# A change to a kernel

A Trainium2 kernel in raw Bass for eight cores. Each change is traced through the code before it is run; then its result is given, and at the end why.

## The inputs

From the reference program:

~~~python
kernel_name = 'mk_decoder_postln_d2_seqx_r4_b2f7f0'
~~~

The reference program's inputs, by name, type and shape, before any split over the cores:

~~~text
x: float32 [2, 1024, 256]
ctx_1024: float32 [2, 77, 256]
fside_1x16xSxS2_0: float32 [1, 16, 1024, 77]
mask_Bx1xSxS2_ik1: int32 [2, 1, 1024, 77]
L0_attn_gamma_h: float32 [256]
L0_attn_wq_h: float32 [256, 512]
L0_attn_wkv_h: float32 [256, 1024]
L0_attn_wo_h: float32 [512, 256]
L0_attn_ln_g: float32 [256]
L0_attn_ln_b: float32 [256]
L0_attn_wqkv_l: float32 [256, 1536]
L0_attn_wo_l: float32 [512, 256]
L0_attn_rt_q: float32 [256]
L0_attn_rt_kv: float32 [256]
L0_xattn_Wq: float32 [256, 256]
L0_xattn_bq: float32 [256]
L0_xattn_Wk: float32 [256, 256]
L0_xattn_bk: float32 [256]
L0_xattn_Wv: float32 [256, 256]
L0_xattn_bv: float32 [256]
L0_xattn_Wo: float32 [256, 256]
L0_ffn_fast_b: float32 [16, 16]
L0_ffn_w_fc: float32 [1024, 256]
L0_ffn_w_proj: float32 [256, 1024]
L0_ffn_u: float32 [1024, 16]
L0_ffn_v: float32 [16, 256]
L0_ffn_gate: float32 []
L1_attn_qkv_w: float32 [768, 256]
L1_attn_temperature: float32 [16, 1, 1]
L1_attn_proj_w: float32 [256, 256]
L1_attn_proj_b: float32 [256]
L1_xattn_w_out: float32 [256, 256]
L1_ffn_v_first: float32 [4, 512, 256]
L1_ffn_capital_shares: float32 [3]
L1_ffn_ln1_w: float32 [256]
L1_ffn_ln1_b: float32 [256]
L1_ffn_ln2_w: float32 [256]
L1_ffn_ln2_b: float32 [256]
L1_ffn_Wr: float32 [256, 256]
L1_ffn_Wv: float32 [256, 256]
L1_ffn_Wo: float32 [256, 256]
L1_ffn_Ws: float32 [256, 256]
L1_ffn_K_rwkv: float32 [2, 256, 1024]
L1_ffn_V_rwkv: float32 [2, 1024, 256]
L1_ffn_conf_rwkv: float32 [2, 256]
L1_ffn_W1: float32 [256, 256]
L1_ffn_W2: float32 [256, 256]
L1_ffn_W3: float32 [256, 256]
L1_ffn_conf_trans: float32 [256]
L1_ffn_w_diff: float32 [256]
L1_ffn_W_aff: float32 [256, 3]
L1_ffn_W_bridge: float32 [256, 256]
~~~

## The kernel

This version passes the check below. Parts that the changes do not touch are left out, as marked.

~~~python
from contextlib import ExitStack
import concourse.bass as bass
from concourse import mybir
F32 = mybir.dt.float32
FR = mybir.dt.float32r
BF16 = mybir.dt.bfloat16
I32 = mybir.dt.int32
ALU = mybir.AluOpType
ACT = mybir.ActivationFunctionType
AXX = mybir.AxisListType.X
P = 128
B, N, D = 2, 1024, 256
T = N // P
U = T // 2
DC = D // P
NC = 512
NH = N // NC
CORES = 8
CPB = CORES // B
NO = N // CPB
TO = NO // P
PAD = 64
NP = N + 2 * PAD
H0, DH = 8, 64
PAIRS = H0 * DH // P
NSEL = 256
KEYS = 256
H, DK = 16, 16
WIN = 64
S2 = 77
HG = 4
HID = 1024
HT = HID // P
RANK = 16
COMB = 6
ROWS = COMB * DK + 1
WP = PAIRS * (T + 2)
LEAD = 6
COMPARE_AFTER = (6, 10)
HIGH_AFTER = 26
EXPERT = ("Wr", "Wv", "Wo", "Ws", "W1", "W2", "W3")
NEG = -1.0e30
EPS = 1.0e-5
FIRST_CONSTS = 4
MASK_CONSTS = 10
CONSTS = 22
ONCE = 10
class Ring:
    def __init__(self, name, banks, full, free):
        self.name, self.banks, self.full, self.free = name, banks, full, free
    def bank(self, k):
        return self.banks[k % len(self.banks)]
def decoder(nc, a, out):
    ctx = ExitStack()
    with ctx:
        def sb(name, cols, dt=F32, parts=P):
            return ctx.enter_context(nc.sbuf_tensor(name, [parts] + list(cols), dt))
        def sem(name):
            return ctx.enter_context(nc.semaphore(name))
        X = sb("X", [T, D])
        with ExitStack() as space:
            OHT = space.enter_context(nc.sbuf_tensor("OHT", [P, NSEL // P, N], FR))
        XN = sb("XN", [T, D])
        XT = sb("XT", [2, DC, NP], FR)
        XO = sb("XO", [TO, D])
        XOT = sb("XOT", [DC, NO])
# ... lines 67 to 72 left out
        ctxT = sb("ctxT", [DC, S2])
        ctxV = sb("ctxV", [D], parts=S2)
# ... lines 75 to 81 left out
        headm = sb("headm", [8])
# ... lines 83 to 88 left out
        gatew = sb("gatew", [DC, 8])
        bvb = sb("bvb", [D], parts=S2)
        nhalf = sb("nhalf", [32])
        st = sb("st", [T, 6])
# ... lines 93 to 111 left out
        def overlay(name, off, cols):
            with ExitStack() as space:
                if off:
                    space.enter_context(nc.sbuf_tensor(f"before_{name}", [P, off], F32))
                return space.enter_context(nc.sbuf_tensor(name, [P] + list(cols), FR))
        XS = overlay("XS", 0, [2, T, D])
        OH = overlay("OH", 4096, [4, 2, NSEL])
# ... lines 119 to 128 left out
        SQ = overlay("SQ", 0, [NH, 2, HT, NC])
        wkv1P = overlay("wkv1P", 24576, [2, DC, 2 * D])
        R = sb("R", [34816])
        def r(off, *dims, parts=P):
            n = 1
            for d in dims:
                n *= d
            v = R[0:parts, off:off + n]
            if len(dims) == 2:
                return v.rearrange("p (a b) -> p a b", a=dims[0])
            if len(dims) == 3:
                return v.rearrange("p (a b c) -> p a b c", a=dims[0], b=dims[1])
            if len(dims) == 4:
                return v.rearrange("p (a b c d) -> p a b c d", a=dims[0], b=dims[1], c=dims[2])
            return v
        wqkv = r(0, DC, 3 * 512)
        E = r(0, 2, H0, KEYS)
        Srow = r(4096, 2, N)
        junk = R[:, 31232:33280].bitcast(BF16).rearrange("p (i n) -> p i n", i=4)
        PT = r(4096, 3, 4, P)
# ... lines 149 to 162 left out
        def hk(p):
            return r(12288 + 512 * p if p < 2 else 5632 + 512 * (p - 2), 2, KEYS)
# ... lines 165 to 169 left out
        sc1, hi1, lo1, hi2, lo2 = r(10240, HID), r(11264, HID), r(12288, HID), r(20736, D), r(20992, D)
        lr_v, lr_p, lr_fb, lr_u = r(26016, D, parts=RANK), r(26272, D, parts=RANK), r(26528, RANK, parts=RANK), r(26624, HID, parts=RANK)
        maskI = R[0:S2, 4096:5120].bitcast(I32)
        maskN = r(5120, N, parts=S2)
        oTx = r(15360, DC, N)
        AT = r(31744, 6, NC, parts=S2)
        hr = r(26624, 4, NC)
        sqf = r(28672, 2, NC)
        Y = r(29696, 2, D)
        KT = R[:, 0:8192].bitcast(BF16).rearrange("p (h n) -> p h n", h=H)
        QT = R[:, 8192:8192 + H * NO // 2].bitcast(BF16).rearrange("p (h n) -> p h n", h=H)
        V32 = r(16384, T, H, 32)
        Pb = r(20480, 4, 4, NO)
        QS = R[:, 20480:20480 + 776 * 4].bitcast(BF16).rearrange("p (r s h c) -> p r s h c", r=2, s=2, h=H)
        qkn = r(23584, 512)
        OTp = r(24576, 4, NO)
        OS = r(28672, NO)
        RC = r(29184, NO)
        r1 = r(29696, 512)
        qrest = r(30208, 512)
        junkf = r(30720, 2, D)
        wqkv1 = r(31232, DC, 3 * D)
        projp = r(32768, 4, D)
        kblk1 = r(0, DC, 8, S2)
        vpad1 = r(1232, H, 32, parts=S2)
        w_out = r(1744, DC, D)
        biasb = r(8192, TO, H, S2)
        SC = r(2256, TO, H, S2)
        PTx = r(11888, 2, H, P, parts=S2)
        oT1 = r(28672, DC, NO)
        XP = r(29696, TO, D)
        w7 = r(16384, 7, DC, D)
        Krw = r(20480, 2, DC, HID)
        Vrw = r(24576, 2, HT, D)
        SG = r(8192, DC, NO)
        G = r(9216, DC, NO)
        ST = r(10240, DC, NO)
        TT = r(11264, DC, NO)
        SS2 = r(12288, DC, NO)
        He = r(0, 2, HT, NO)
        PS = ctx.enter_context(nc.psum_tensor("PS", [P, 8, 512], F32))
        bk = [PS[:, i, :] for i in range(8)]
        def ring(name, banks):
            return Ring(name, banks, sem(f"{name}_full"), sem(f"{name}_free"))
        A = ring("act_bank", [bk[i] for i in (0, 1, 2, 3)])
        V = ring("dve_bank", [bk[i] for i in (4, 5, 6, 7)])
        SR = ring("score_bank", [bk[i] for i in (4, 5, 6, 7)])
        TR = ring("probT_bank", [bk[i] for i in (1, 2)])
        OR = ring("wout_bank", [bk[i] for i in (0, 3)])
        S1 = ring("self_bank", [PS[:, 2 * i:2 * i + 2, :] for i in range(3)])
        O1 = ring("sout_bank", [bk[6]])
        R1 = ring("den_bank", [bk[7]])
        ld_xT = sem("ld_xT")
        ld_wqkv = sem("ld_wqkv")
# ... lines 224 to 228 left out
        ld_wout = sem("ld_wout")
# ... lines 230 to 254 left out
        sqh_ready = sem("sqh_ready")
# ... lines 256 to 266 left out
        v_zero = sem("v_zero")
        vpad1_zero = sem("vpad1_zero")
        mask_ready = sem("mask_ready")
        masked = sem("masked")
        sq_ready = sem("sq_ready")
# ... lines 272 to 274 left out
        ot_ready = sem("ot_ready")
        kv1_ready = sem("kv1_ready")
        mx_ready = sem("mx_ready")
        sc_shift = sem("sc_shift")
# ... lines 279 to 289 left out
        marks = {}
# ... lines 291 to 301 left out
            def __init__(self, e):
                self.e, self.n, self.k = e, {}, 0
            def step(self):
                self.k += 1
                return 1
            def steps(self):
                return self.k
            def job(self, q):
                return self.n.get(q.name, 0)
            def bank(self, q):
                return q.bank(self.job(q) - 1)
            def take(self, q):
                self.n[q.name] = self.job(q) + 1
                return self.job(q)
            def claim(self, q):
                self.n[q.name] = self.job(q) + 1
                return self.job(q) > len(q.banks)
            def space(self, q):
                return self.job(q) - len(q.banks)
            def total(self, q, k=None):
                return self.job(q) if k is None else k
        def part(i, w, s, step=1, n=1):
            v = QS[:, i, w, :, 0:96].rearrange("p h (s d) -> p h s d", d=DK)
            return v[:, :, s] if n == 1 else v[:, :, s:s + step * (n - 1) + 1:step]
        def rep(v, n):
            return v.unsqueeze(2).to_broadcast([P, H, n, DK])
        def heads(buf, i):
            return buf[:, D * i:D * i + D].rearrange("p (h d) -> p h d", h=H)
        @block.tensor
        def _(pe):
# ... lines 332 to 335 left out
            def accumulate(dst, pairs, first=True, last=True):
                for i, (lhsT, rhs) in enumerate(pairs):
                    ins = mm(dst, lhsT, rhs, start=(first and i == 0), stop=(last and i == len(pairs) - 1))
                return ins
            def split3(wide, moving):
                return [(wide(0), moving(0)), (wide(0), moving(1)), (wide(1), moving(0))]
            def turn(u, src, q=V):
                xn[0] += 1
                pe.wait_ge(xn_ready, xn[0])
                if g.claim(q):
                    pe.wait_ge(q.free, g.space(q))
                s = g.bank(q)
                for c in range(DC):
                    for j in range(2):
                        ins = pe.transpose(s[:, 256 * c + P * j:256 * c + P * j + P],
                                           src[:, 2 * u + j, P * c:P * c + P], ident[:])
                ins.then_inc(q.full, 1)
                mark("turn", q)
            def await_turned():
                pe.wait_ge(V.free, g.total(V, marks["turn"][-1]))
            def turn_own(src):
                if g.claim(A):
                    pe.wait_ge(A.free, g.space(A))
                s = g.bank(A)
                for c in range(DC):
                    for j in range(TO):
                        ins = pe.transpose(s[:, NO * c + P * j:NO * c + P * j + P], src[:, j, P * c:P * c + P], ident[:])
                ins.then_inc(A.full, 1)
            def xo(c, t):
                return XOT[:, c, P * t:P * t + P]
            def xt(i, c, t):
                return XT[:, i, c, PAD + P * t:PAD + P * t + P]
            def xh(i, c, n):
                return XT[:, i, c, PAD + NC * n:PAD + NC * n + NC]
            def project(w, rhs):
                return [pair for c in range(DC) for pair in split3(lambda i: w(i, c), lambda i: rhs(i, c))]
            def mark(name, q):
                marks.setdefault(name, []).append(g.job(q))
            def routes(k):
                for n in range(NH):
                    if g.claim(A):
                        pe.wait_ge(A.free, g.space(A))
                    accumulate(g.bank(A), [(rtb[:, k, c], xT0[:, c, NC * n:NC * n + NC]) for c in range(DC)]).then_inc(A.full, 1)
                mark("srow", A)
# ... lines 380 to 473 left out
            def probs(k):
                i, p = k // PAIRS, k % PAIRS
                pe.wait_ge(e_norm, (k + 1))
                if g.claim(TR):
                    pe.wait_ge(TR.free, g.space(TR))
                s = g.bank(TR)
                for e in range(2):
                    for c in range(2):
                        ins = pe.transpose(s[:, P * (2 * e + c):P * (2 * e + c) + P],
                                           E[:, i % 2, 2 * p + e, P * c:P * c + P], ident[:])
                ins.then_inc(TR.full, 1)
# ... lines 485 to 498 left out
            def project_context():
                pe.wait_ge(SR.free, WP)
                pe.wait_ge(ld_once, 16 * ONCE)
                pe.wait_ge(ld_ctx, 32)
                if g.claim(V):
                    pe.wait_ge(V.free, g.space(V))
                s = g.bank(V)
                for m in range(DC):
                    accumulate(s[:, P * m:P * m + S2], [(xw[:, 1, c, P * m:P * m + P], ctxT[:, c]) for c in range(DC)])
                accumulate(s[0:S2, 256:512], [(ctxT[:, c], xw[:, 2, c]) for c in range(DC)]).then_inc(V.full, 1)
            wbank = [None]
            for k in range(-LEAD, WP + 1):
# ... lines 511 to 528 left out
            for u in range(U):
                if u == 2:
# ... lines 531 to 538 left out
                    mm(g.bank(V)[0:RANK, 0:D], lr_fb, lr_v, start=True, stop=True).then_inc(V.full, 1)
                    mark("lr", V)
                if u == 3:
                    pe.wait_ge(abs_sum, 2)
# ... lines 543 to 559 left out
                ins.then_inc(V.full, 1)
            mark("l0", V)
            turn(1, X)
            pe.wait_ge(V.free, g.total(V, marks["lr"][0]))
            for c in range(DC):
                for n in range(NH):
                    if g.claim(A):
                        pe.wait_ge(A.free, g.space(A))
                    mm(g.bank(A), lr_p[:, P * c:P * c + P], lr_u[:, NC * n:NC * n + NC], start=True, stop=True).then_inc(A.full, 1)
            mark("lowrank", A)
            pe.wait_ge(xw0_split, 1)
            for n in range(NH):
                await_turned()
                for m in range(DC):
# ... lines 574 to 579 left out
                    accumulate(s, project(lambda i, c: xw0[:, i, c, P * m:P * m + P], lambda i, c: xh(i, c, n))).then_inc(V.full, 1)
                    mark("q", V)
            pe.wait_ge(kb_split, 1)
            slot = [None]
            mark("silu", A)
            def silu_scores(k):
                n, h = k // H, k % H
                if g.claim(A):
                    pe.wait_ge(A.free, g.space(A))
                s = g.bank(A)
                accumulate(s[0:S2], split3(lambda i: kbP[:, i, h // 8, h % 8],
                                           lambda i: (qH, qL)[i][:, h // 8, NC * n:NC * n + NC])).then_inc(A.full, 1)
            def silu_out(k):
                h = k % H
                if k % 8 == 0:
                    if g.claim(V):
                        pe.wait_ge(V.free, g.space(V))
                    slot[0] = g.bank(V)
                pe.wait_ge(masked, (k + 1))
                j = 32 * ((h % 8) // 2)
                ins = mm(slot[0][j:j + 32, :], vpad0[:, h], AT[:, k % 6], start=(h % 2 == 0), stop=(h % 2 == 1))
                if k % 8 == 7:
                    ins.then_inc(V.full, 1)
            for k in range(NH * H + 4):
                if k < NH * H:
                    silu_scores(k)
                if k >= 4:
                    silu_out(k - 4)
            mark("xout", V)
            pe.wait_ge(V.free, g.total(V))
            for u in range(U):
# ... lines 611 to 621 left out
            for n in range(NH):
                await_turned()
                for m in range(HT):
                    if n == 0 and m == 2:
                        turn(2, X)
                        turn(3, X)
                    if g.claim(A):
                        pe.wait_ge(A.free, g.space(A))
                    s = g.bank(A)
                    accumulate(s, project(lambda i, c: W1P[:, i, c, P * m:P * m + P], lambda i, c: xh(i, c, n))).then_inc(A.full, 1)
                    mark("relu", A)
            own_turned = []
            for u in range(U):
                if u == U - 1:
                    turn(0, X)
                if g.claim(V):
                    pe.wait_ge(V.free, g.space(V))
                s = g.bank(V)
                pe.wait_ge(sq_ready, (HT * (u // 2 + 1)))
                for j in range(2):
                    q = P * (2 * (u % 2) + j)
                    ins = accumulate(s[:, D * j:D * j + D], [(SQ[:, u // 2, i, k, q:q + P], W2P[:, k]) for k in range(HT) for i in range(2)])
                ins.then_inc(V.full, 1)
            for u in range(1, U):
                turn(u, X)
            pe.wait_ge(wkv1_split, 2)
            def split_T(i):
                pe.wait_ge(qs_ready, (i + 1))
                src = QS[:, i % 2, 1] if i < T else QS[:, i - T, 0]
                for hh in range(2):
                    if g.claim(A):
                        pe.wait_ge(A.free, g.space(A))
                    s = g.bank(A).bitcast(BF16)
                    for h in range(8):
                        ins = pe.transpose(s[0:ROWS, P * h:P * h + P], src[:, 8 * hh + h], identb[:])
                    ins.then_inc(A.full, 1)
                mark("split", A)
            def project_kv(t):
                pe.wait_ge(V.free, g.total(V, marks["turn"][t // 2 - U]))
                if g.claim(V):
                    pe.wait_ge(V.free, g.space(V))
                accumulate(g.bank(V), project(lambda i, c: xt(i, c, t), lambda i, c: wkv1P[:, i, c])).then_inc(V.full, 1)
                mark("qk", V)
            def project_q():
                pe.wait_ge(ld_wqkv1, 16)
                pe.wait_ge(ld_w1, 16 * (H + 1))
                pe.wait_ge(A.free, g.total(A, own_turned[0]))
                if g.claim(V):
                    pe.wait_ge(V.free, g.space(V))
                s = g.bank(V)
                for j in range(TO):
                    ins = accumulate(s[:, D * j:D * j + D], [(xo(c, j), wqkv1[:, c, 0:D]) for c in range(DC)])
                ins.then_inc(V.full, 1)
                mark("qk", V)
            for t in range(T + TO + 2):
                if t < T:
# ... lines 678 to 687 left out
            pe.wait_ge(V.free, g.total(V))
            units = [(hg, kt) for hg in range(HG) for kt in range(T)]
            def self_scores(k):
                hg, kt = units[k]
                if g.claim(S1):
                    pe.wait_ge(S1.free, g.space(S1))
                s = g.bank(S1).rearrange("p b (e n) -> p (b e) n", e=2)
                for j in range(4):
                    h = 4 * hg + j
                    ins = mm(s[:, j], KT[0:ROWS, h, P * kt:P * kt + P], QT[0:ROWS, h], start=True, stop=True)
                ins.then_inc(S1.full, 1)
            def self_out(k):
# ... lines 700 to 708 left out
                if kt == T - 1:
                    ins.then_inc(O1.full, 1)
                mark("pb", S1)
            def spread(i):
                pe.wait_ge(O1.free, g.total(O1, i + 1))
                if g.claim(R1):
                    pe.wait_ge(R1.free, g.space(R1))
                mm(g.bank(R1)[:, 0:NO], selden[:], OS, start=True, stop=True).then_inc(R1.full, 1)
            self_scores(0)
            self_scores(1)
            for k in range(len(units)):
                if k + 2 < len(units):
                    self_scores(k + 2)
                self_out(k)
                if k % T == 2 and k > T:
                    spread(k // T - 1)
            spread(HG - 1)
            pe.wait_ge(S1.free, g.total(S1))
            pe.wait_ge(ot_ready, HG)
            if g.claim(V):
                pe.wait_ge(V.free, g.space(V))
            s = g.bank(V)
            for j in range(TO):
                ins = accumulate(s[:, D * j:D * j + D], [(OTp[:, k, P * j:P * j + P], projp[:, k]) for k in range(4)])
            ins.then_inc(V.full, 1)
            mark("self", V)
            pe.wait_ge(xn_ready, 4 * U + 1)
            turn_own(XO)
            pe.wait_ge(A.free, g.total(A))
            pe.wait_ge(kv1_ready, 1)
            def cross_scores(t):
                for m in range(DC):
                    for hh in range(2):
                        if g.claim(V):
                            pe.wait_ge(V.free, g.space(V))
                        s = g.bank(V)
                        mm(s[:, 0:4 * S2], xo(m, t), kblk1[:, m, 4 * hh:4 * hh + 4].rearrange("p h k -> p (h k)"),
                           start=True, stop=True).then_inc(V.full, 1)
            def cross_probs(t):
                for i in range(4):
                    pe.wait_ge(en_ready, 2 * t + i // 2 + 1)
                    if g.claim(A):
                        pe.wait_ge(A.free, g.space(A))
                    s = g.bank(A)
                    for h in range(4):
                        ins = pe.transpose(s[0:S2, P * h:P * h + P], SC[:, t, 4 * i + h], ident[:])
                    ins.then_inc(A.full, 1)
                mark("cp", A)
            def cross_values(t):
                pe.wait_ge(A.free, g.total(A, marks["cp"][t]))
                if g.claim(V):
                    pe.wait_ge(V.free, g.space(V))
                s = g.bank(V)
                for h in range(H):
                    m, j = h // 8, 32 * ((h % 8) // 2)
                    ins = mm(s[j:j + 32, P * m:P * m + P], vpad1[:, h], PTx[:, t, h], start=(h % 2 == 0), stop=(h % 2 == 1))
                ins.then_inc(V.full, 1)
            cross_scores(0)
# ... lines 767 to 776 left out
            for j in range(TO):
                ins = accumulate(s[:, D * j:D * j + D], [(oT1[:, c, P * j:P * j + P], w_out[:, c]) for c in range(DC)])
            ins.then_inc(V.full, 1)
            mark("cross", V)
            Wr, Wv, Wo, Ws, W1, W2, W3 = range(7)
            def wide(q, w, src):
                if g.claim(q):
                    pe.wait_ge(q.free, g.space(q))
                s = g.bank(q)
                for m in range(DC):
                    ins = accumulate(s[:, NO * m:NO * m + NO], [(w7[:, w, c, P * m:P * m + P], src(c)) for c in range(DC)])
                ins.then_inc(q.full, 1)
            def own(c):
                return XOT[:, c]
# ... lines 791 to 794 left out
            wide(A, Wr, own)
            mark("sg", A)
            wide(V, Wv, own)
            wide(A, Ws, own)
            mark("st", A)
            pe.wait_ge(V.free, g.total(V))
            if g.claim(V):
# ... lines 802 to 807 left out
            wide(A, W2, lambda c: ST[:, c])
            mark("ss2", A)
            pe.wait_ge(xn_ready, 4 * U + 4)
            turn_own(XN)
            pe.wait_ge(A.free, g.total(A))
            pe.wait_ge(ld_exp, 64)
            for x in range(2):
                for i in range(HT // 2):
# ... lines 816 to 821 left out
                    ins.then_inc(A.full, 1)
                    mark("expert_relu", A)
            if g.claim(V):
                pe.wait_ge(V.free, g.space(V))
# ... lines 826 to 830 left out
            for x in range(2):
# ... lines 832 to 837 left out
                ins.then_inc(V.full, 1)
            mark("expert", V)
            pe.wait_ge(tt_ready, 1)
            if g.claim(V):
# ... lines 842 to 845 left out
            ins.then_inc(V.full, 1)
            mark("end", V)
            pe.wait_ge(V.free, g.total(V))
            pe.wait_ge(A.free, g.total(A))
        @block.sync
        def _(sp):
            g = Eng(sp)
            for u in range(U):
                sp.dma_start(X[:, 2 * u:2 * u + 2], a["x"][256 * u:256 * u + 256, :].rearrange("(t p) d -> p t d", p=P)).then_inc(ld_x[u], 16)
            for dst, src in (
                (cols[:, 12:13], a["gate"].partition_broadcast(P)),
# ... lines 857 to 863 left out
                (xw[:, 2], a["Wv0"].rearrange("(c p) n -> p c n", p=P)),
                (xw[:, 3], a["Wo0"].rearrange("(c p) n -> p c n", p=P)),
            ):
                sp.dma_start(dst, src).then_inc(ld_once, 16)
            sp.wait_ge(pt_used, WP)
            sp.dma_start(W1T, a["w_fcT"].rearrange("(c p) n -> p c n", p=P)).then_inc(ld_fc, 16)
            sp.dma_start(W2T, a["w_projT"].rearrange("(c p) n -> p c n", p=P)).then_inc(ld_proj, 16)
            for dst, src in ((lr_v, a["v"]), (lr_u, a["uT"]), (lr_fb, a["fbT"])):
                sp.dma_start(dst, src).then_inc(ld_low, 16)
            sp.wait_ge(V.full, g.total(V, marks["l0"][0]))
            sp.dma_start(maskI, a["maskT"]).then_inc(ld_mask, 16)
            sp.wait_ge(V.full, g.total(V, marks["xout"][0]))
            sp.wait_ge(ffn_w_ready, 2)
            sp.dma_start(wqkv1, a["qkv1T"].rearrange("(c p) n -> p c n", p=P)).then_inc(ld_wqkv1, 16)
            sp.wait_ge(projp_zero, 1)
            for h in range(H):
                sp.dma_start(projp[32 * (h % HG):32 * (h % HG) + DK, h // HG], a["projT"][DK * h:DK * h + DK, :]).then_inc(ld_w1, 16)
            sp.dma_start(projp[DK:DK + 1, 0], a["proj_b"]).then_inc(ld_w1, 16)
            sp.wait_ge(V.full, g.total(V, marks["self"][0]))
            sp.dma_start(w_out, a["w_out"].rearrange("(c p) n -> p c n", p=P)).then_inc(ld_wout, 16)
            for t in range(TO):
                sp.dma_start(biasb[:, t], a["fside"][:, P * t:P * t + P, :].rearrange("h q k -> q h k")).then_inc(ld_bias[t], 16)
            for w in EXPERT:
                sp.dma_start(w7[:, EXPERT.index(w)], a[w].rearrange("(c p) n -> p c n", p=P)).then_inc(ld_w7, 16)
            for x in range(2):
                sp.dma_start(Krw[:, x], a["K_rwkv"][x].rearrange("(c p) n -> p c n", p=P)).then_inc(ld_exp, 16)
                sp.dma_start(Vrw[:, x], a["V_rwkv"][x].rearrange("(c p) n -> p c n", p=P)).then_inc(ld_exp, 16)
            sp.wait_ge(xn_ready, 4 * U + 5)
            sp.dma_start(out.rearrange("(t p) d -> p t d", p=P), XO[:]).then_inc(st_out, 16)
            sp.wait_ge(st_out, 16)
        @block.gpsimd
        def _(pool):
            steps = [0]
            def seq(ins):
                steps[0] += 1
                ins.then_inc(const_ready, 1)
                pool.wait_ge(const_ready, steps[0])
            def sel(ap, op, fill, base, pattern, cm):
                seq(pool.affine_select(out=ap, in_=ap, compare_op=op, fill=fill, base=base, pattern=pattern,
                                       channel_multiplier=cm))
            seq(pool.memset(ones[:], 1.0))
# ... lines 905 to 910 left out
            def rstd_unit(u=None):
                k = norm[0]
                norm[0] += 1
                u = k % U if u is None else u
                pool.wait_ge(ve_ready, (k + 1))
                pool.tensor_tensor(rstd[:, 2 * u:2 * u + 2], ve[:, 2 * u:2 * u + 2], nhalf[:, 0:2], ALU.pow).then_inc(rstd_ready, 1)
# ... lines 917 to 934 left out
            seq(pool.memset(selden[:], 0.0))
            sel(selden[:].rearrange("p (g m) -> p g m", g=4), ALU.not_equal, 1.0, -DK, [[-32, 4], [0, 32]], 1)
            seq(pool.memset(headm[:], 1.0))
            sel(headm[:], ALU.is_ge, 0.0, 0, [[-DK, 8]], 1)
            sel(headm[:], ALU.is_ge, 0.0, DK - 1, [[DK, 8]], -1)
            seq(pool.iota(iota[:], pattern=[[1, NSEL]], base=0, channel_multiplier=0,
                          allow_small_or_imprecise_dtypes=True))
# ... lines 942 to 947 left out
            pool.wait_ge(A.full, g.total(A, marks["turn"][U - 1]))
            pool.tensor_tensor(xs, X[:], rn0[:].unsqueeze(2).to_broadcast([P, T, D]), ALU.mult).then_inc(xs_plain, 1)
            pool.wait_ge(xs_plain, 1)
            pool.wait_ge(xs_high, T)
# ... lines 952 to 959 left out
            for k in range(WP):
                pool.wait_ge(rs_ready, (k + 1))
                i, h = k // PAIRS, 2 * (k % PAIRS)
                pool.tensor_tensor(E[:, i % 2, h:h + 2], E[:, i % 2, h:h + 2],
                                         rs[:, i % 2, h:h + 2].unsqueeze(2).to_broadcast([P, 2, KEYS]), ALU.mult).then_inc(e_norm, 1)
                if k == 4:
                    pool.wait_ge(ld_wheavy, 64)
# ... lines 967 to 982 left out
            def next_w(ins, n):
                ins.then_inc(w_step, 1)
                pool.wait_ge(w_step, n)
            def wide1(v):
                return v.unsqueeze(1).to_broadcast([P, DC, HID])
            pool.wait_ge(cmp_ready, 1)
            next_w(pool.tensor_tensor(above1, above1, W1T, ALU.subtract), 3)
            next_w(pool.tensor_tensor(above1, above1, wide1(sc1), ALU.mult), 4)
            pool.wait_ge(cmp_ready, 2)
            pool.tensor_tensor(W2P[:], above2, W2T, ALU.subtract).then_inc(ffn_w_ready, 1)
            pool.wait_ge(ffn_w_ready, 1)
            pool.wait_ge(A.free, g.total(A, marks["lowrank"][0]))
            next_w(pool.tensor_tensor(above1, above1, lowrank, ALU.add), 5)
            pool.wait_ge(w1_high, 1)
            pool.tensor_tensor(W1P[:, 1], above1, W1P[:, 0].bitcast(F32), ALU.subtract).then_inc(ffn_w_ready, 1)
            for u in range(U):
                rstd_unit()
            pool.wait_ge(V.full, g.total(V, marks["xout"][0]))
            pool.memset(projp, 0.0).then_inc(projp_zero, 1)
            pool.wait_ge(ld_wqkv1, 16)
            next_w(pool.tensor_copy(wkv1P[:, 0], wqkv1[:, :, D:3 * D]), 6)
            pool.tensor_tensor(wkv1P[:, 1], wqkv1[:, :, D:3 * D], wkv1P[:, 0].bitcast(F32), ALU.subtract).then_inc(wkv1_split, 2)
            pool.wait_ge(A.full, g.total(A, marks["relu"][-1]))
            pool.memset(V32[:, :, :, DK + 1:32], 0.0).then_inc(v_zero, 1)
            pool.memset(V32[:, :, :, DK:DK + 1], 1.0).then_inc(v_zero, 1)
            for u in range(U):
                rstd_unit()
            for i in range(T + 1):
                cols_i = slice(i, i + 1) if i < T else slice(T, T + TO)
                pool.wait_ge(ssq_ready, i + 1 if i < T else T + TO)
                pool.tensor_scalar(rqk[:, cols_i], ssq[:, cols_i], 1e-24, None, ALU.max).then_inc(pool_step, 1)
                pool.wait_ge(pool_step, i + 1)
                pool.tensor_tensor(rqk[:, cols_i], rqk[:, cols_i], nhalf[:, cols_i], ALU.pow).then_inc(rqk_ready, 1)
                if i >= 1:
                    pool.wait_ge(mid_ready, i)
                    k = (i - 1) % 2
                    pool.tensor_tensor(part(k, 1, 5), heads(r1, k), part(k, 1, 3), ALU.subtract).then_inc(qs_ready, 1)
            pool.wait_ge(R1.full, HG)
            pool.memset(vpad1, 0.0).then_inc(vpad1_zero, 1)
            rstd_unit(0)
            for k in range(2 * TO):
                t, half = k // 2, slice(8 * (k % 2), 8 * (k % 2) + 8)
                pool.wait_ge(mx_ready, k + 1)
                pool.tensor_tensor(SC[:, t, half], SC[:, t, half], mx[:, t, half].unsqueeze(2).to_broadcast([P, 8, S2]), ALU.subtract).then_inc(sc_shift, 1)
            rstd_unit(0)
            rstd_unit(0)
            rstd_unit(0)
            pool.tensor_tensor(XO[:], XO[:], XP, ALU.add).then_inc(x2_ready, 1)
            rstd_unit(0)
            assert norm[0] == 4 * U + 5, norm[0]
        @block.scalar
        def _(act):
            g = Eng(act)
            act.dma_start(cols[:, 14:26], a["vecB"]).then_inc(ld_routes, 16)
            act.dma_start(cols[:, 0:10], a["vecA"]).then_inc(ld_routes, 16)
            act.dma_start(xT0, a["xT"].rearrange("(c p) n -> p c n", p=P)).then_inc(ld_xT, 16)
            act.dma_start(wqkv, a["wqkv_l"].rearrange("(c p) n -> p c n", p=P)).then_inc(ld_wqkv, 16)
            act.dma_start(ctxT[:], a["ctxT"].rearrange("(c p) n -> p c n", p=P)).then_inc(ld_ctx, 16)
            act.dma_start(ctxV[:], a["ctx"]).then_inc(ld_ctx, 16)
            def evac_own(scale=None, bias=None):
                act.wait_ge(A.full, g.take(A))
                s = g.bank(A).rearrange("p (c n) -> p c n", c=DC)
                for c in range(DC):
                    if scale is None:
                        ins = act.activation(XOT[:, c], s[:, c], ACT.Copy)
                    else:
                        ins = act.activation(XOT[:, c], s[:, c], ACT.Identity, scale=cols[:, scale + c:scale + c + 1],
                                             bias=cols[:, bias + c:bias + c + 1])
                ins.then_inc(A.free, 1)
            turned = [0]
            def evac_scaled(u):
                act.wait_ge(A.full, g.take(A))
                s = g.bank(A).rearrange("p (c n) -> p c n", c=DC)
                if u >= 2:
                    act.wait_ge(xt_ready, u - 1)
                for plain in (True, False):
                    for c in range(DC):
                        dst = xy[:, u % 2, c] if plain else XT[:, 0, c, PAD + 256 * u:PAD + 256 * u + 256]
                        ins = act.activation(dst, s[:, c], ACT.Identity, scale=cols[:, c:c + 1], bias=cols[:, 2 + c:3 + c])
                ins.then_inc(A.free, 1)
            def evac_T(u):
                k = turned[0]
                turned[0] += 1
                job = marks["turn"][U + k]
                act.wait_ge(V.full, job)
                act.activation(XT[:, 0, :, PAD + 256 * u:PAD + 256 * u + 256],
                               V.bank(job - 1).rearrange("p (c n) -> p c n", c=DC), ACT.Copy).then_inc(xth_ready, 1)
# ... lines 1070 to 1121 left out
            def window_exp(k):
                i, p = k // PAIRS, k % PAIRS
                if i >= 2:
                    act.wait_ge(TR.full, g.total(TR, k + 1 - 2 * PAIRS))
                act.wait_ge(SR.full, g.take(SR))
                s = g.bank(SR).rearrange("p (e k) -> p e k", e=2)
                act.wait_ge(nm_ready, (k + 1))
                for e in range(2):
                    h = 2 * p + e
                    ins = act.activation(E[:, i % 2, h], s[:, e], ACT.Exp, scale=DH ** -0.5,
                                         bias=nm[:, i % 2, h:h + 1], accum_out=sm[:, i % 2, h:h + 1])
                ins.then_inc(SR.free, 1)
            def window_out(i):
                g.take(OR)
                act.wait_ge(pt_used, PAIRS * (i + 1))
                s = g.bank(OR).rearrange("p (m q) -> p m q", m=PAIRS)
                if i < T:
                    if i >= 1:
                        act.wait_ge(ot_low, i)
                    act.activation(oTs, s, ACT.Copy)
                    act.activation(oTH[:, :, P * i:P * i + P], s, ACT.Copy).then_inc(OR.free, 1)
                else:
                    act.activation(hqT[:, :, P * (i - T):P * (i - T) + P], s, ACT.Copy).then_inc(OR.free, 1)
# ... lines 1145 to 1171 left out
            for k in range(NH * H):
                act.wait_ge(A.full, g.take(A))
                s = g.bank(A)
                if k >= 6:
                    act.wait_ge(masked, (k - 5))
                act.activation(AT[:, k % 6], s[0:S2], ACT.Silu, scale=DK ** -0.5).then_inc(A.free, 1)
                if k == HIGH_AFTER:
                    act.wait_ge(w_step, 5)
# ... lines 1180 to 1196 left out
            def squares(t):
                act.wait_ge(V.full, g.total(V, marks["qk"][t]))
                s = V.bank(marks["qk"][t] - 1)
                for w in range(1 if t < T else TO):
                    k = t + w
                    if k >= 2:
                        act.wait_ge(ssq_ready, (k - 1))
                    act.activation(junkf[:, k % 2], s[:, D * w:D * w + D], ACT.Square, accum_out=ssq[:, k:k + 1]).then_inc(ssq_ready, 1)
            def split_evac(i):
                for hh in range(2):
                    act.wait_ge(A.full, g.take(A))
                    s = g.bank(A).bitcast(BF16).rearrange("p (h n) -> p h n", h=8)
                    if i < T:
                        dst = KT[0:ROWS, 8 * hh:8 * hh + 8, P * i:P * i + P]
                    else:
                        dst = QT[0:ROWS, 8 * hh:8 * hh + 8, P * (i - T):P * (i - T) + P]
                    act.activation(dst, s[0:ROWS], ACT.Copy).then_inc(A.free, 1)
# ... lines 1214 to 1227 left out
            for k in range(2 * TO):
                t, half = k // 2, slice(8 * (k % 2), 8 * (k % 2) + 8)
                act.wait_ge(sc_shift, k + 1)
                act.activation(SC[:, t, half], SC[:, t, half], ACT.Exp, scale=DK ** -0.5).then_inc(sc_exp, 1)
            for t in range(TO):
                for i in range(4):
# ... lines 1234 to 1249 left out
        def _(dve):
            tt, ts, stt = dve.tensor_tensor, dve.tensor_scalar, dve.scalar_tensor_tensor
            g = Eng(dve)
            def done(ins):
                ins.then_inc(dve_step, g.step())
                dve.wait_ge(dve_step, g.steps())
            unit = [0]
            def stats(u, q=None, of=X, to=None, scale=None):
                x = of[:, 2 * u:2 * u + 2]
                to = of if to is None else to
                if q is not None:
                    dve.wait_ge(q.full, g.take(q))
                    s = g.bank(q).rearrange("p (t d) -> p t d", t=2)
                    if scale is None:
                        tt(to[:, 2 * u:2 * u + 2], s, x, ALU.add).then_inc(q.free, 1)
                        dve.wait_ge(q.free, g.total(q))
                    else:
                        tt(Y, s, scale[:].unsqueeze(1).to_broadcast([P, 2, D]), ALU.mult).then_inc(q.free, 1)
                        dve.wait_ge(q.free, g.total(q))
                        tt(to[:, 2 * u:2 * u + 2], Y, x, ALU.add).then_inc(dve_step, g.step())
                        dve.wait_ge(dve_step, g.steps())
                for j in range(2):
                    ins = dve.bn_stats(st[:, 2 * u + j], to[:, 2 * u + j])
                ins.then_inc(dve_step, g.step())
                dve.wait_ge(dve_step, g.steps())
                for j in range(2):
                    ins = dve.bn_aggr(mv[:, 2 * u + j], st[:, 2 * u + j])
                ins.then_inc(dve_step, g.step())
                dve.wait_ge(dve_step, g.steps())
                ts(ve[:, 2 * u:2 * u + 2], mv[:, 2 * u:2 * u + 2, 1], EPS, None, ALU.add).then_inc(ve_ready, 1)
            def normalise(u, dst, src=X):
                unit[0] += 1
                dve.wait_ge(rstd_ready, (unit[0]))
                for t in (2 * u, 2 * u + 1):
                    ins = ts(dst[:, t], src[:, t], mv[:, t, 0:1], rstd[:, t:t + 1], ALU.subtract, ALU.mult)
                ins.then_inc(xn_ready, 1)
            def split_scaled(u):
                dve.wait_ge(A.free, g.total(A, marks["turn"][u]))
                tt(XT[:, 1, :, PAD + 256 * u:PAD + 256 * u + 256], xy[:, u % 2],
                   XT[:, 0, :, PAD + 256 * u:PAD + 256 * u + 256].bitcast(F32), ALU.subtract).then_inc(xt_ready, 1)
            turned = [0]
            def split_T(u):
                turned[0] += 1
                g.take(V)
                dve.wait_ge(xth_ready, turned[0])
                tt(XT[:, 1, :, PAD + 256 * u:PAD + 256 * u + 256], g.bank(V).rearrange("p (c n) -> p c n", c=DC),
                   XT[:, 0, :, PAD + 256 * u:PAD + 256 * u + 256].bitcast(F32), ALU.subtract).then_inc(V.free, 1)
# ... lines 1297 to 1327 left out
            def scrap(n):
                if len(scraps) >= 4:
                    dve.wait_ge(dve_step, (scraps[-4]))
                scraps.append(g.k + 1)
                return junk[:, (len(scraps) - 1) % 4, 0:n]
# ... lines 1333 to 1367 left out
            def window_max(k):
                i, p = k // PAIRS, k % PAIRS
                dve.wait_ge(SR.full, g.total(SR, k + 1))
                s = SR.bank(k).rearrange("p (e k) -> p e k", e=2)
                dve.tensor_reduce(mx[:, i % 2, 2 * p:2 * p + 2], s, AXX, ALU.max).then_inc(dve_step, g.step())
                dve.wait_ge(dve_step, g.steps())
                ts(nm[:, i % 2, 2 * p:2 * p + 2], mx[:, i % 2, 2 * p:2 * p + 2], -(DH ** -0.5), None,
                         ALU.mult).then_inc(nm_ready, 1)
            def window_sum(k):
                i, p = k // PAIRS, k % PAIRS
                dve.wait_ge(SR.free, g.total(SR, k + 1))
                dve.reciprocal(rs[:, i % 2, 2 * p:2 * p + 2], sm[:, i % 2, 2 * p:2 * p + 2]).then_inc(rs_ready, 1)
# ... lines 1380 to 1413 left out
            def halves(lo, hi, scale):
                ts(hi, scale, 0.5, None, ALU.mult)
                ts(lo, scale, -0.5, None, ALU.mult).then_inc(dve_step, g.step())
                dve.wait_ge(dve_step, g.steps())
            def scales(u):
                if u == 2:
                    for n in range(NH):
                        dve.wait_ge(V.full, g.take(V))
                        ts(sc1[:, NC * n:NC * n + NC], g.bank(V), 1.0 / D, 1e-5, ALU.mult, ALU.max).then_inc(V.free, 1)
                    dve.wait_ge(V.full, g.take(V))
                    ts(lr_p, g.bank(V)[0:RANK, 0:D], cols[0:RANK, 12:13], None, ALU.mult).then_inc(V.free, 1)
                if u == 3:
                    dve.wait_ge(V.full, g.take(V))
                    ts(sc2[:], g.bank(V)[:, 0:D], 1.0 / HID, 1e-5, ALU.mult, ALU.max).then_inc(V.free, 1)
            def low_query(n, m):
                g.take(V)
                dve.wait_ge(qh_ready, DC * n + m + 1)
                cut = slice(NC * n, NC * n + NC)
                stt(qL[:, m, cut], g.bank(V), cols[:, 6 + m:7 + m], qH[:, m, cut].bitcast(F32), ALU.add, ALU.subtract).then_inc(V.free, 1)
            def compare(i):
                w, above, hi, lo = ((W1T, above1, hi1, lo1), (W2T, above2, hi2, lo2))[i // 2]
                rows = DC if i < 2 else HT
                if i % 2 == 0:
                    halves(lo, hi, (sc1, sc2[:])[i // 2])
                    tt(above, w, hi.unsqueeze(1).to_broadcast([P, rows, hi.shape[1]]), ALU.is_gt)
                else:
                    tt(w, w, lo.unsqueeze(1).to_broadcast([P, rows, lo.shape[1]]), ALU.is_lt).then_inc(cmp_ready, 1)
            def between_turns():
                compare(0)
                low_query(0, 0)
# ... lines 1444 to 1480 left out
            for i in range(2):
                dve.tensor_copy(QS[:, i, 0, :, 96:97], negc[:].unsqueeze(2))
                ins = dve.memset(QS[:, i, 1, :, 96:97], 1.0)
            ins.then_inc(dve_step, g.step())
            for t in range(T + 1):
# ... lines 1486 to 1488 left out
                if t < T:
# ... lines 1490 to 1493 left out
                    ts(part(i, 1, 0, 1, 3), rep(x, 3), rqk[:, t:t + 1], None, ALU.mult).then_inc(dve_step, g.step())
                    dve.tensor_copy(V32[:, t, :, 0:DK], heads(s, 1))
                    dve.wait_ge(dve_step, g.steps())
                    stt(rest, x, rqk[:, t:t + 1], part(i, 1, 0), ALU.mult, ALU.subtract).then_inc(V.free, 1)
                    dve.wait_ge(V.free, g.total(V))
                    dve.tensor_copy(part(i, 1, 3, 1, 2), rep(rest, 2)).then_inc(mid_ready, 1)
                else:
                    for j in range(TO):
                        ins = stt(heads(qkn, j), heads(s, j), rqk[:, T + j:T + j + 1],
                                  tinv[:].unsqueeze(2).to_broadcast([P, H, DK]), ALU.mult, ALU.mult)
                    ins.then_inc(V.free, 1)
                    dve.wait_ge(V.free, g.total(V))
                    for j in range(TO):
                        x, rest = heads(qkn, j), heads(r1, j)
                        done(dve.tensor_copy(part(j, 0, 1, 2, 3), rep(x, 3)))
                        done(tt(rest, x, part(j, 0, 1), ALU.subtract))
                        done(dve.tensor_copy(part(j, 0, 2, 2, 2), rep(rest, 2)))
                        dve.wait_ge(qs_ready, T)
                        tt(part(j, 0, 0), rest, part(j, 0, 2), ALU.subtract).then_inc(qs_ready, 1)
            for hg in range(HG):
                if hg:
                    dve.wait_ge(ot_ready, hg)
                dve.wait_ge(O1.full, g.take(O1))
                dve.tensor_copy(OS, g.bank(O1)[:, 0:NO]).then_inc(O1.free, 1)
                dve.wait_ge(R1.full, g.take(R1))
                dve.reciprocal(RC, g.bank(R1)[:, 0:NO]).then_inc(R1.free, 1)
                dve.wait_ge(R1.free, g.total(R1))
                tt(OTp[:, hg], OS, RC, ALU.mult).then_inc(ot_ready, 1)
            dve.wait_ge(vpad1_zero, 1)
            for m in range(DC):
                tt(kblk1[:, m], ctxT[:, m].unsqueeze(1).to_broadcast([P, 8, S2]),
                   headm[:].unsqueeze(2).to_broadcast([P, 8, S2]), ALU.mult)
            v = ctxV[:].rearrange("p (i e d) -> p i e d", e=2, d=DK)
            vp = vpad1.rearrange("p (i e) c -> p i e c", e=2)
            for e in range(2):
                ins = dve.tensor_copy(vp[:, :, e, DK * e:DK * e + DK], v[:, :, e])
            ins.then_inc(kv1_ready, 1)
            stats(0, V, XO)
            normalise(0, XO, XO)
            def cross_max(k):
                t, half = k // 2, slice(8 * (k % 2), 8 * (k % 2) + 8)
                dve.wait_ge(ld_bias[t], 16)
                for i in range(2 * (k % 2), 2 * (k % 2) + 2):
                    dve.wait_ge(V.full, g.take(V))
                    s = g.bank(V)[:, 0:4 * S2].rearrange("p (h k) -> p h k", h=4)
                    tt(SC[:, t, 4 * i:4 * i + 4], s, biasb[:, t, 4 * i:4 * i + 4], ALU.add).then_inc(V.free, 1)
                dve.wait_ge(V.free, g.total(V))
                dve.tensor_reduce(mx[:, t, half], SC[:, t, half], AXX, ALU.max).then_inc(mx_ready, 1)
            def cross_norm(k):
                t, half = k // 2, slice(8 * (k % 2), 8 * (k % 2) + 8)
                dve.wait_ge(sc_exp, k + 1)
                done(dve.tensor_reduce(sm[:, t, half], SC[:, t, half], AXX, ALU.add))
                done(dve.reciprocal(rs[:, t, half], sm[:, t, half]))
                tt(SC[:, t, half], SC[:, t, half], rs[:, t, half].unsqueeze(2).to_broadcast([P, 8, S2]), ALU.mult).then_inc(en_ready, 1)
            for k in range(2 * TO + 2):
                if k < 2 * TO:
# ... lines 1550 to 1566 left out
            def shares():
# ... lines 1568 to 1574 left out
                def step(ins):
                    ins.then_inc(dve_step, g.step())
                    dve.wait_ge(dve_step, g.steps())
                step(tt(bids[:], conf, cap[:].unsqueeze(1).to_broadcast([P, TO, 3]), ALU.mult))
                step(tt(bids[:], bids[:], lg[:, :, 3:4].to_broadcast([P, TO, 3]), ALU.mult))
                step(tt(bids[:], bids[:], lg[:, :, 4:7], ALU.add))
                b0, b1, b2 = (bids[:, :, i:i + 1] for i in range(3))
# ... lines 1582 to 1616 left out
def kernel(**inputs):
# ... lines 1618 to 1621 left out
    def a(name):
        return _np.asarray(inputs[name])
    def columns(*names):
        return _np.concatenate([a(n).reshape(DC, P).T for n in names], 1)
    shared = {
# ... lines 1627 to 1636 left out
        "qkv1T": a("L1_attn_qkv_w").T, "temp": a("L1_attn_temperature").reshape(H), "projT": a("L1_attn_proj_w").T,
        "proj_b": a("L1_attn_proj_b").reshape(1, D), "w_out": a("L1_xattn_w_out"),
        "capital": a("L1_ffn_capital_shares"), "Wr": a("L1_ffn_Wr"), "Wv": a("L1_ffn_Wv"),
        "Wo": a("L1_ffn_Wo"), "Ws": a("L1_ffn_Ws"), "K_rwkv": a("L1_ffn_K_rwkv"), "V_rwkv": a("L1_ffn_V_rwkv"),
# ... lines 1641 to 1644 left out
    for core in range(CORES):
# ... lines 1646 to 1655 left out
    for name, x in maps[0].items():
        aps[name[3:-5]] = nc.dram_tensor(name, x.shape, _mybir.dt.from_np(x.dtype), kind="ExternalInput").ap()
    out = nc.dram_tensor("out_0_dram", (NO, D), F32, kind="ExternalOutput").ap()
# ... lines 1659 to 1662 left out
~~~

## The check

Each version is built for the chip and then run in the instruction-level simulator with its race detector on. The run must end, and the outputs must be finite and agree with the reference within bounds. A version can fail by a data race, a semaphore race, a deadlock, NaN or inf, wrong values, a read of memory that it has not written, or a refusal by the build. The simulator fills memory that was never written with NaN and refuses most reads of bytes that still belong to an earlier tile. The race detector takes semaphore waits and drains, with what follows from them, as order. Queue order serves between TensorE's matmuls and transposes, except in the row-tile case below; on another engine it does not order a compute instruction's write after an earlier compute instruction's read, whatever the distance. It also counts as data races, when nothing orders them, two engines on one PSUM bank and 32-partition quadrant, reads included; two matmuls from different row tiles of one tiling mode into one bank and quadrant; and two Pool instructions in which different Q7 cores both read or both write the same 16 partitions, the cores being counted from each operand's start partition. A wait on an engine's compute instruction covers its earlier compute instructions. Most reads of SBUF or PSUM bytes last written under another tensor's name are refused, padding included.

## Change 1, to the kernel above

~~~diff
--- before.py
+++ after.py
@@ -190,12 +190,12 @@
         junkf = r(30720, 2, D)
         wqkv1 = r(31232, DC, 3 * D)
         projp = r(32768, 4, D)
-        kblk1 = r(0, DC, 8, S2)
-        vpad1 = r(1232, H, 32, parts=S2)
-        w_out = r(1744, DC, D)
-        biasb = r(8192, TO, H, S2)
+        biasb = r(10240, TO, H, S2)
+        w_out = r(12704, DC, D)
+        kblk1 = r(13216, DC, 8, S2)
+        vpad1 = r(14448, H, 32, parts=S2)
         SC = r(2256, TO, H, S2)
-        PTx = r(11888, 2, H, P, parts=S2)
+        PTx = r(4720, 2, H, P, parts=S2)
         oT1 = r(28672, DC, NO)
         XP = r(29696, TO, D)
         w7 = r(16384, 7, DC, D)
@@ -642,6 +642,7 @@
                     q = P * (2 * (u % 2) + j)
                     ins = accumulate(s[:, D * j:D * j + D], [(SQ[:, u // 2, i, k, q:q + P], W2P[:, k]) for k in range(HT) for i in range(2)])
                 ins.then_inc(V.full, 1)
+            mark("ffn", V)
             for u in range(1, U):
                 turn(u, X)
             pe.wait_ge(wkv1_split, 2)
@@ -735,7 +736,7 @@
             pe.wait_ge(xn_ready, 4 * U + 1)
             turn_own(XO)
             pe.wait_ge(A.free, g.total(A))
-            pe.wait_ge(kv1_ready, 1)
+            pe.wait_ge(kv1_ready, 4)
             def cross_scores(t):
                 for m in range(DC):
                     for hh in range(2):
@@ -879,10 +880,11 @@
             for h in range(H):
                 sp.dma_start(projp[32 * (h % HG):32 * (h % HG) + DK, h // HG], a["projT"][DK * h:DK * h + DK, :]).then_inc(ld_w1, 16)
             sp.dma_start(projp[DK:DK + 1, 0], a["proj_b"]).then_inc(ld_w1, 16)
-            sp.wait_ge(V.full, g.total(V, marks["self"][0]))
+            sp.wait_ge(V.full, g.total(V, marks["ffn"][0]))
             sp.dma_start(w_out, a["w_out"].rearrange("(c p) n -> p c n", p=P)).then_inc(ld_wout, 16)
             for t in range(TO):
                 sp.dma_start(biasb[:, t], a["fside"][:, P * t:P * t + P, :].rearrange("h q k -> q h k")).then_inc(ld_bias[t], 16)
+            sp.wait_ge(V.full, g.total(V, marks["self"][0]))
             for w in EXPERT:
                 sp.dma_start(w7[:, EXPERT.index(w)], a[w].rearrange("(c p) n -> p c n", p=P)).then_inc(ld_w7, 16)
             for x in range(2):
@@ -1017,8 +1019,15 @@
                     pool.wait_ge(mid_ready, i)
                     k = (i - 1) % 2
                     pool.tensor_tensor(part(k, 1, 5), heads(r1, k), part(k, 1, 3), ALU.subtract).then_inc(qs_ready, 1)
-            pool.wait_ge(R1.full, HG)
             pool.memset(vpad1, 0.0).then_inc(vpad1_zero, 1)
+            for m in range(DC):
+                pool.tensor_tensor(kblk1[:, m], ctxT[:, m].unsqueeze(1).to_broadcast([P, 8, S2]),
+                                   headm[:].unsqueeze(2).to_broadcast([P, 8, S2]), ALU.mult).then_inc(kv1_ready, 1)
+            v = ctxV[:].rearrange("p (i e d) -> p i e d", e=2, d=DK)
+            vp = vpad1.rearrange("p (i e) c -> p i e c", e=2)
+            pool.wait_ge(vpad1_zero, 1)
+            for e in range(2):
+                pool.tensor_copy(vp[:, :, e, DK * e:DK * e + DK], v[:, :, e]).then_inc(kv1_ready, 1)
             rstd_unit(0)
             for k in range(2 * TO):
                 t, half = k // 2, slice(8 * (k % 2), 8 * (k % 2) + 8)
@@ -1519,15 +1528,6 @@
                 dve.reciprocal(RC, g.bank(R1)[:, 0:NO]).then_inc(R1.free, 1)
                 dve.wait_ge(R1.free, g.total(R1))
                 tt(OTp[:, hg], OS, RC, ALU.mult).then_inc(ot_ready, 1)
-            dve.wait_ge(vpad1_zero, 1)
-            for m in range(DC):
-                tt(kblk1[:, m], ctxT[:, m].unsqueeze(1).to_broadcast([P, 8, S2]),
-                   headm[:].unsqueeze(2).to_broadcast([P, 8, S2]), ALU.mult)
-            v = ctxV[:].rearrange("p (i e d) -> p i e d", e=2, d=DK)
-            vp = vpad1.rearrange("p (i e) c -> p i e c", e=2)
-            for e in range(2):
-                ins = dve.tensor_copy(vp[:, :, e, DK * e:DK * e + DK], v[:, :, e])
-            ins.then_inc(kv1_ready, 1)
             stats(0, V, XO)
             normalise(0, XO, XO)
             def cross_max(k):
~~~

### Trace

1. Hunks in order.
 - Layout: biasb, w_out, kblk1, vpad1 and PTx get new offsets in R; SC stays.
 - PE adds `mark("ffn", V)` after the layer-0 FFN output loop.
 - PE now waits `kv1_ready` for 4, formerly 1.
 - SP issues w_out and biasb after `marks["ffn"][0]`; the EXPERT loads keep the `marks["self"][0]` wait.
 - Pool drops `wait_ge(R1.full, HG)` and builds kblk1 and vpad1.
 - DVE loses that block and its `vpad1_zero` wait.

2. New extents, in fp32 columns of R:
 - biasb is 2·16·77 = 2464, so 10240..12704.
 - w_out is 512, so 12704..13216.
 - kblk1 is 2·8·77 = 1232, so 13216..14448.
 - vpad1 is 512, so 14448..14960.
 - SC is 2256..4720, and PTx is 4096 long, 4720..8816.
 These do not overlap one another, and all lie below 34816.

3. Which other tensors share these bytes? `overlay` closes its space before R is allocated, so SQ at offset 0 holds 2·2·8·512 = 16384 columns, the same bytes as R 0..16384. All four early-filled buffers therefore lie on SQ. Those fills must follow the last SQ read, which is the PE `accumulate(... SQ[:, u // 2, i, k, q:q + P] ...)` at u = 3.

4. Does SP wait long enough? At u = 3 `turn(0, X)` takes its V job first, then the SQ job claims the next one and ends with `ins.then_inc(V.full, 1)`. The mark follows the loop, so it records that last job. V.full is raised only by PE, once per job, and the Trainium skill's TensorE page says matmuls start and complete in program order. Reaching the marked count therefore means all SQ reads are over. The SQ writers precede them through `sq_ready` (8 for u = 0 and 1, 16 for u = 2 and 3). Older tenants of 10240..14960, such as sc1, hi1 and lo1, had already yielded to SQ, so they are ordered further back.

5. Is the mark available to SP, and is SP able to reach it? The tensor block is traced before the sync block, so `marks["ffn"]` exists. No `"ffn"` mark shows elsewhere in the printed lines. SP has just passed `projp_zero`, which Pool raises after `xout`; nothing PE needs before the FFN mark comes from the moved loads. The w7, Krw and Vrw loads at 16384 and up still wait for self, so V32 and Pb remain protected.

6. What is live in 10240..14960 from there until cross attention?
 - KT is 0..8192 and QT 8192..10240.
 - V32 is 16384..20480; QS and then Pb start at 20480.
 - OTp is 24576..25600; OS, RC, r1, qrest, junkf and wqkv1 lie at 28672 and above.
 biasb starts exactly where QT ends, so the self phase does not touch the moved buffers.

7. Pool's early write: does something order it after SQ? The last trip, i = 8, waits `ssq_ready` for T + TO = 10. ACT raises that in `squares(8)` after V.full of the `project_q` job, and PE issued that job after all SQ matmuls. Pool therefore follows SQ without the removed R1 wait.

8. Are Pool's inputs loaded? Pool has no direct `ld_ctx` wait in the printed lines. PE waits `ld_ctx` 32 in `project_context`, which covers both the ctxT and ctxV loads (16 each). The chain PE, V.full, ACT `squares`, `ssq_ready`, Pool carries that forward. headm comes from Pool's own `seq` steps, each followed by a wait on its completion.

9. Pool against itself:
 - The memset of vpad1 raises `vpad1_zero` to 1.
 - The two kblk1 multiplies write m = 0 at 13216..13832 and m = 1 at 13832..14448, away from vpad1.
 - `pool.wait_ge(vpad1_zero, 1)` then precedes both copies. Copy e = 0 writes columns 0..16 of even heads, and e = 1 writes columns 16..32 of odd heads, so they are disjoint.
 - All operands start at partition 0, so one core serves the same 16 partitions each time.
 Operands are SBUF fp32 with shapes [128, 8, 77] and [77, 8, 16], and no PSUM. Elementwise multiply and copy are Pool operations, and a broadcast Pool input already occurs in `wide1`.

10. kv1_ready: 2 multiplies and 2 copies add one each, 4 in total, all from Pool. PE waits for 4, the whole sum, so no subset of increments can satisfy it. PE reads kblk1 in `cross_scores` and vpad1 in `cross_values`, both later. Could Pool block before the fourth? Its only new wait is on its own memset, so no cycle arises; the following `rstd_unit(0)` waits for `ve_ready` from `stats(0, V, XO)`, and DVE no longer waits on Pool to reach that.

11. DVE's lost wait: `vpad1_zero` ordered the removed writes and implied R1.full 4. DVE itself takes all four R1 jobs, and `stats` waits V.full of the self output. `normalise` waits `rstd_ready`. DVE also passed `qs_ready` T earlier, which follows Pool's r1 reads. Nothing remaining depended on the removed wait.

12. PTx over KT and QT: PE reads KT and QT in self scores. PTx is filled from A banks that PE transposes in `cross_probs`, later on PE; whichever evacuation engine the partly unseen loop uses, it must wait A.full of that transpose to have data. The old KT and QT writes reached PE before the scores read them. The fill loop and the code around `cross_values` are left out in part, but in the fill loop only PTx's address changes. SC ends at 4720, where PTx begins.

13. Expert-phase aliases:
 - SG 8192..8704 now lies on PTx; its value comes from the Wr matmul, after `cross_values` on PE.
 - ST 10240..10752 and TT 11264..11776 lie on biasb.
 - SS2 12288..12800 lies on biasb and the first 96 columns of w_out.
 DVE's biasb additions raise V.free and feed `en_ready`, which PE waits for before `cross_probs`, so the expert matmuls come afterwards. w_out is read by PE itself before W2. He, 0..4096, misses PTx. These reuses are ordered by data that PE produces later.

14. First reads under the right name: biasb and w_out are written completely by DMA as R, kblk1 completely by Pool, and vpad1 by memset over all 77 partitions. DVE still waits `ld_bias[t]` for 16. PE's `ld_wout` wait lies in a left-out range that the change does not alter. Values are the same products and copies as before.

15. Weighing: the riskiest new access is the early fill of bytes that SQ owned. For the DMA it closes on the V.full wait at the FFN mark, and for Pool on `ssq_ready` 10. No race, hang, stale read or illegal operand followed from the printed lines, so the forecast is a pass, with small doubt from left-out code.

Verdict before the run: it passes the check (chance of passing: 90 in 100).

### Result

The version passed the check. It also gave the right result on a Trainium2 chip.

## Why change 1 passed

A near version failed with a data race:

~~~text
RaceCondition: Single-core race (core 0)
WRITE(SQ) without proper synchronization with prior op WRITE(R) that updates ld_wout to 16, but this WRITE only waited on ld_wout >= 0. The prior op is SDMA packets on HWDGE queue of SP (qSPDynamicHW) engines 0,1,2,3,4,5,6,7,8,9,10,11,12,13,14,15 (#38 on engine 0).
Prior Instruction I-2693 :  SP DMACopy out=[dt.float32@R_set+12704:[[34816, 128], [256, 2], [1, 256]]] in=[dt.float32@in_w_out_dram_set:[[256, 128], [32768, 2], [1, 256]]] queue=qSPDynamicHW mode=Copy oob_is_err=True cce_op=AluOpType.bypass single_packet=False ant_dge_precooked=True  update:S[ld_wout]+=16
[cut]
~~~

From that version to this one:

~~~diff
--- before.py
+++ after.py
@@ -643,4 +643,5 @@
                     ins = accumulate(s[:, D * j:D * j + D], [(SQ[:, u // 2, i, k, q:q + P], W2P[:, k]) for k in range(HT) for i in range(2)])
                 ins.then_inc(V.full, 1)
+            mark("ffn", V)
             for u in range(1, U):
                 turn(u, X)
@@ -880,4 +881,5 @@
                 sp.dma_start(projp[32 * (h % HG):32 * (h % HG) + DK, h // HG], a["projT"][DK * h:DK * h + DK, :]).then_inc(ld_w1, 16)
             sp.dma_start(projp[DK:DK + 1, 0], a["proj_b"]).then_inc(ld_w1, 16)
+            sp.wait_ge(V.full, g.total(V, marks["ffn"][0]))
             sp.dma_start(w_out, a["w_out"].rearrange("(c p) n -> p c n", p=P)).then_inc(ld_wout, 16)
             for t in range(TO):
@@ -1003,13 +1005,4 @@
             next_w(pool.tensor_copy(wkv1P[:, 0], wqkv1[:, :, D:3 * D]), 6)
             pool.tensor_tensor(wkv1P[:, 1], wqkv1[:, :, D:3 * D], wkv1P[:, 0].bitcast(F32), ALU.subtract).then_inc(wkv1_split, 2)
-            pool.memset(vpad1, 0.0).then_inc(vpad1_zero, 1)
-            for m in range(DC):
-                pool.tensor_tensor(kblk1[:, m], ctxT[:, m].unsqueeze(1).to_broadcast([P, 8, S2]),
-                                   headm[:].unsqueeze(2).to_broadcast([P, 8, S2]), ALU.mult).then_inc(kv1_ready, 1)
-            v = ctxV[:].rearrange("p (i e d) -> p i e d", e=2, d=DK)
-            vp = vpad1.rearrange("p (i e) c -> p i e c", e=2)
-            pool.wait_ge(vpad1_zero, 1)
-            for e in range(2):
-                pool.tensor_copy(vp[:, :, e, DK * e:DK * e + DK], v[:, :, e]).then_inc(kv1_ready, 1)
             pool.wait_ge(A.full, g.total(A, marks["relu"][-1]))
             pool.memset(V32[:, :, :, DK + 1:32], 0.0).then_inc(v_zero, 1)
@@ -1027,4 +1020,13 @@
                     k = (i - 1) % 2
                     pool.tensor_tensor(part(k, 1, 5), heads(r1, k), part(k, 1, 3), ALU.subtract).then_inc(qs_ready, 1)
+            pool.memset(vpad1, 0.0).then_inc(vpad1_zero, 1)
+            for m in range(DC):
+                pool.tensor_tensor(kblk1[:, m], ctxT[:, m].unsqueeze(1).to_broadcast([P, 8, S2]),
+                                   headm[:].unsqueeze(2).to_broadcast([P, 8, S2]), ALU.mult).then_inc(kv1_ready, 1)
+            v = ctxV[:].rearrange("p (i e d) -> p i e d", e=2, d=DK)
+            vp = vpad1.rearrange("p (i e) c -> p i e c", e=2)
+            pool.wait_ge(vpad1_zero, 1)
+            for e in range(2):
+                pool.tensor_copy(vp[:, :, e, DK * e:DK * e + DK], v[:, :, e]).then_inc(kv1_ready, 1)
             rstd_unit(0)
             for k in range(2 * TO):
~~~

The risk is reuse of bytes. `SQ` is 2·2·8·512 = 16384 columns at offset 0, and without a later gate SP and Pool can reach the early fills at 10240..14960 of `R` before the layer-0 FFN is done with it. In the code, SP waits `sp.wait_ge(V.full, g.total(V, marks["ffn"][0]))`. That count comes with PE's last `SQ` matmuls, which themselves waited for `sq_ready`, so every `SQ` write and read is over. Before the change, the wait on `marks["self"][0]` covered this.

In the near version the last gate before the w_out load was `projp_zero`, which follows `xout`, before the FFN fills `SQ`. The message says that a `WRITE(SQ)` was not ordered after the DMA's write at `R_set+12704`: it had waited on `ld_wout >= 0` only. Columns 12704..13216 lie inside `SQ`. The cut message does not name the engine that wrote `SQ`.

Pool's block sat too early in the same way, after `wkv1_split`. The likely second race there is not named. In the passing version the block follows the loop whose last trip waits `ssq_ready` for 10, which ACT raises after PE's later `project_q` or `project_kv` jobs. The rule is the checker's: accesses to shared bytes by different engines, one of them a write, need an order made by waits or drains, with what follows from them.

The trace in hindsight. The forecast was right. Steps 3, 4 and 7 decided it: `SQ` covers 0..16384, the FFN mark closes the DMA fills, and `ssq_ready` 10 closes Pool's. The near run confirms step 3's overlap at 12704.

Step 10 is false in "DVE no longer waits on Pool to reach that": DVE still passes `dve.wait_ge(qs_ready, T)`. Pool's 8 increments for it come before the new block, so no cycle follows.

Step 7's order of the `qk` jobs, step 12's fill of PTx and step 14's `ld_wout` wait rest on left-out lines. The pass settles those doubts for the checker, and the correct chip result is reported separately.

To carry over. When a load or fill is moved earlier into bytes that an overlay also names, find the overlay's last reader and check that the new wait counts past it, for each engine that fills.
